# A change to a kernel

A Trainium2 kernel in raw Bass. Each change is traced through the code before it is run; then its result is given, and at the end why.

## The inputs

From the reference program:

~~~python
kernel_name = 'mk_conv_attn_hybrid_d2_conv_nchw256_a6ef21'
~~~

The reference program's inputs, by name, type and shape:

~~~text
x: float32 [4, 256, 64, 64]
L0_conv_Wq: float32 [256, 256]
L0_conv_bq: float32 [256]
L0_conv_Wk: float32 [256, 256]
L0_conv_bk: float32 [256]
L0_conv_Wv: float32 [256, 256]
L0_conv_bv: float32 [256]
L0_conv_Wo: float32 [256, 256]
L0_conv_bo: float32 [256]
L1_attn_Wp: float32 [128, 256]
L1_attn_bp: float32 [128]
L1_attn_Wg: float32 [1, 128]
L1_ffn_router_w: float32 [8, 256]
L1_ffn_w1: float32 [8, 256, 256]
L1_ffn_b1: float32 [8, 256]
L1_ffn_w2: float32 [8, 256, 256]
L1_ffn_b2: float32 [8, 256]
~~~

## The kernel

This version passes the check below. Parts that the changes do not touch are left out, as marked.

~~~python
import concourse.bass as bass
from concourse import mybir
from contextlib import ExitStack
LAG = {"N": -2, "A": -1, "V": -1, "B": 0, "C": 1, "D": 2, "E": 3, "S": 4}
EVERY = {}
def stage_runs(stage, at, blocks):
    return 0 <= at < blocks and at % EVERY.get(stage, 1) == 0
def stage_count(stage, at, blocks):
    return -(-min(max(at, 0), blocks) // EVERY.get(stage, 1))
class Iteration:
    def __init__(self, base, off, blocks):
        self.base, self.off, self.blocks = base, off, blocks
    def runs(self, stage):
        if self.base is not None:
            return True
        return stage_runs(stage, self.off - LAG[stage], self.blocks)
    def block(self, stage):
        at = self.off - LAG[stage]
        return at if self.base is None else self.base * 2 + at
    def pair(self, stage, back=0):
        at = (self.off - LAG[stage] - back) // 2
        return at if self.base is None else self.base + at
    def parity(self, stage):
        return (self.off - LAG[stage]) % 2
    def before(self):
        return Iteration(self.base, self.off - 1, self.blocks)
    def after(self):
        return Iteration(self.base, self.off + 1, self.blocks)
class Signal:
    def __init__(self, sem, order):
        self.sem, self.order = sem, order.split()
# ... lines 32 to 48 left out
    def wait(self, eng, it, event):
        if it.runs(event[0]):
            eng.wait_ge(self.sem, self.count(it, event))
# ... lines 52 to 55 left out
def hybrid(nc, x, wqT, wkT, wvT, wo, bq, bk, bv, bo, wpT, bp, wg, rwT, w1, b1, w2, b2, out):
# ... lines 57 to 64 left out
    P = 128
    NI, C, H, W = x.shape
    CC = C // P
    HW = H * W
    NT = NI * HW
    ROWS = 8
    BT = ROWS * W
    KT = BT // P
    IB = H // ROWS
    NB = NI * IB
# ... lines 75 to 79 left out
    A = wpT.shape[1]
    E = rwT.shape[1]
    WIN = 64
    SCALE = float(C) ** -0.5
    EPS, TOKEN_EPS = 1e-5, 1e-5
    FAR = 1e30
    CAP = NT + BT
    NJ = 2 * NT // BT + E
# ... lines 88 to 90 left out
    xv = x.rearrange("i (c p) h w -> p c i (h w)", p=P)
    ov = out.rearrange("i (c p) h w -> p c i (h w)", p=P)
    ctx = ExitStack()
    with ctx:
        def sb(name, shape, dt=f32):
            return ctx.enter_context(nc.sbuf_tensor(name, shape, dt))
        def sem(name):
            return ctx.enter_context(nc.semaphore(name))
        def sig(name, order):
            return Signal(sem(name), order)
        residual_v = nc.dram_tensor("residual", [NB, P, KT * C], f32).ap()
        sent = nc.dram_tensor("sent", [ROOM, C + 2], f32).ap()
        blanks = nc.dram_tensor("blanks", [E * BT, C + 2], f32).ap()
# ... lines 104 to 110 stand in the diff
        edge = sb("edge", [P, 1])
        halves = sb("halves", [P, 2, 4])
        expert_ids = sb("expert_ids", [P, E])
        wqk2 = sb("wqk2", [P, 2, CC, C], f32r)
# ... lines 115 to 117 left out
        band_prev = sb("band_prev", [P, P], f32r)
        r_bias = sb("r_bias", [P, CC, 1])
        q_const = sb("q_const", [P, 1])
        o_bias = sb("o_bias", [P, CC, 1])
# ... lines 122 to 128 stand in the diff
        band = sb("band", [P, 2, 2, CC, (ROWS + 2) * W], f32r)
        blank = sb("blank", [P, 1, C])
        b2_all = sb("b2_all", [P, E, C])
        b1_all = sb("b1_all", [P, E, CC])
        places = sb("places", [P, NB * KT])
        XROWS = 3
        raw = sb("raw", [P, XROWS, CC, BT + 2 * W])
# ... lines 136 to 141 left out
        base = sb("base", [P, 1, E])
        base0 = sb("base0", [P, 1, E])
        m_bank = [ctx.enter_context(nc.psum_tensor(f"m_bank{i}", [P, 512], f32)) for i in range(4)]
        s_bank = [ctx.enter_context(nc.psum_tensor(f"s_bank{i}", [P, 512], f32)) for i in range(2)]
        t_bank = ctx.enter_context(nc.psum_tensor("t_bank", [P, 512], f32))
        o_bank = ctx.enter_context(nc.psum_tensor("o_bank", [P, 512], f32))
# ... lines 148 to 153 stand in the diff
        wqk = pb("wqk", [P, CC, C])
        wvo = pb("wvo", [P, CC, C + 2])
        wq_s = pb("wq_s", [P, CC, C])
        wk_s = pb("wk_s", [P, CC, C])
        wv_s = pb("wv_s", [P, CC, C])
        wo_s = pb("wo_s", [P, CC, C])
        bq_s = pb("bq_s", [P, CC, 1])
        bk_s = pb("bk_s", [P, CC, 1])
        bv_s = pb("bv_s", [P, CC, 1])
        bo_s = pb("bo_s", [P, CC, 1])
# ... lines 164 to 176 stand in the diff
        x_seen = [sem(f"x_seen{i}") for i in range(XR)]
        x_done = [sem(f"x_done{i}") for i in range(XR)]
        pool_const = sem("pool_const")
        dve_const = sem("dve_const")
# ... lines 181 to 189 stand in the diff
            img, row, slot = blk // IB, blk % IB, blk % XROWS
            for at, n, r in ((W, BT, row * ROWS), (0, W, (row * ROWS + H - 1) % H),
# ... lines 192 to 197 stand in the diff
                for dst, src in ((wq_s, wqT), (wk_s, wkT), (wv_s, wvT), (wo_s, wo), (wp_s, wpT), (rw_s, rwT)):
                    eng.dma_start(dst[:, :, :], src.rearrange("(c p) n -> p c n", p=P)).then_inc(w_in, 16)
                for dst, src in ((bq_s, bq), (bk_s, bk), (bv_s, bv), (bo_s, bo)):
                    eng.dma_start(dst[:, :, :], src.unsqueeze(2)).then_inc(w_in, 16)
                eng.dma_start(bp_s[:, :], bp).then_inc(w_in, 16)
                eng.dma_start(wg_s[:, :], wg).then_inc(w_in, 16)
# ... lines 204 to 217 stand in the diff
                done = 0
# ... lines 219 to 221 left out
                eng.memset(group[:, :], 0.125).then_inc(pool_const, 1)
                done += 1
                eng.wait_ge(pool_const, done)
                eng.memset(halves[:, :, :], -0.5).then_inc(pool_const, 1)
                done += 1
                eng.wait_ge(pool_const, done)
                eng.memset(ones[:, :], 1.0).then_inc(pool_const, 1)
# ... lines 229 to 248 left out
                eng.affine_select(out=ident[:, :], in_=ident[:, :], compare_op=ALU.not_equal, fill=1.0,
                                  base=0, pattern=[[-1, P]], channel_multiplier=1).then_inc(pool_const, 1)
                done += 1
                eng.wait_ge(pool_const, done)
                gv = group[:, :].rearrange("p (a b) -> p a b", b=8)
                eng.affine_select(out=gv, in_=gv, compare_op=ALU.is_ge, fill=0.0,
                                  base=0, pattern=[[-8, P // 8], [0, 8]], channel_multiplier=1).then_inc(pool_const, 1)
                done += 1
                eng.wait_ge(pool_const, done)
                eng.affine_select(out=earlier[:, :], in_=onesb[:, :], compare_op=ALU.is_gt, fill=0.0,
                                  base=0, pattern=[[1, P]], channel_multiplier=-1).then_inc(pool_const, 1)
                done += 1
                eng.wait_ge(pool_const, done)
                eng.affine_select(out=cur_s[:, :], in_=ones[:, :], compare_op=ALU.is_ge, fill=0.0,
                                  base=0, pattern=[[1, P]], channel_multiplier=-1).then_inc(pool_const, 1)
                done += 1
                eng.wait_ge(pool_const, done)
                eng.affine_select(out=prev_s[:, :], in_=ones[:, :], compare_op=ALU.is_ge, fill=0.0,
                                  base=WIN - 1 - P, pattern=[[-1, P]], channel_multiplier=1).then_inc(pool_const, 1)
# ... lines 268 to 275 left out
                eng.affine_select(out=gv, in_=gv, compare_op=ALU.is_ge, fill=0.0,
                                  base=7, pattern=[[8, P // 8], [0, 8]], channel_multiplier=-1).then_inc(pool_const, 1)
                done += 1
                eng.wait_ge(pool_const, done)
                eng.affine_select(out=cur_s[:, :], in_=cur_s[:, :], compare_op=ALU.is_ge, fill=0.0,
                                  base=WIN - 1, pattern=[[-1, P]], channel_multiplier=1).then_inc(pool_const, 1)
# ... lines 282 to 289 left out
                eng.memset(far[0:W, 3, :], FAR).then_inc(pool_const, 1)
                done += 1
                eng.wait_ge(pool_const, done)
                eng.memset(far[W:P, 0, :], FAR).then_inc(pool_const, 1)
# ... lines 294 to 296 left out
                for two, whole in ((wqk2, wqk), (wvo2, wvo)):
# ... lines 298 to 307 stand in the diff
                eng.wait_ge(dve_const, 1)
                def product(bank, cols, lhs, rhs):
                    for d in range(CC):
                        last = eng.matmul(bank[:, cols], lhs(d), rhs(d), start=(d == 0), stop=(d == CC - 1))
                    return last
                for c in range(CC):
                    cs = slice(c * P, c * P + P)
                    product(m_bank[c], slice(0, C), lambda d: wq_s[:, d, cs], lambda d: wk_s[:, d, :])
                    product(m_bank[c], slice(C, C + 1), lambda d: wk_s[:, d, cs], lambda d: bq_s[:, d, :])
                    product(m_bank[c], slice(C + 1, C + 2), lambda d: wq_s[:, d, cs], lambda d: bk_s[:, d, :])
                    product(m_bank[2 + c], slice(0, C), lambda d: wv_s[:, d, cs], lambda d: wo_s[:, d, :])
# ... lines 319 to 330 stand in the diff
                eng.wait_ge(kept, 1)
# ... lines 332 to 338 left out
                eng.activation(q_const[:, :], s_bank[0][:, 0:1], ACT.Copy, scale=-SCALE).then_inc(folded, 1)
# ... lines 340 to 344 left out
            def _(eng):
                for c in range(CC):
                    last = eng.memset(wvo[:, c, C + 1:C + 2], 0.0)
# ... lines 348 to 406 stand in the diff
                eng.tensor_copy(far2[:, 0:REAL].rearrange("p (a b) -> p a b", b=W), far[:, :, 1:W + 1])
# ... lines 408 to 419 stand in the diff
        sm = lb("sm", [P, 2, NBR])
# ... lines 421 to 428 left out
        TT = 4
        tt = lb("tt", [P, TT, KT, C])
# ... lines 431 to 459 left out
        jvec = lb("jvec", [P, NJ])
# ... lines 461 to 471 stand in the diff
        split_h = sem("split_h")
# ... lines 473 to 483 left out
        orders = [" ".join(j for j in JOBS if bank_of[j] == i) for i in range(4)]
# ... lines 485 to 487 left out
        s_taken = [sig(f"s_taken{i}", f"BS{i} BS{i + 2}") for i in range(2)]
# ... lines 489 to 507 left out
        sum_ready = sig("sum_ready", "DR")
# ... lines 509 to 514 left out
        sum_out = [sem(f"sum_out{i}") for i in range(TT)]
        scattered = [sem(f"scattered{i}") for i in range(2)]
        cleared = sem("cleared")
        def alone(eng, *waits):
            for s, v in waits:
                eng.wait_ge(s, v)
            eng.sem_inc(passed, 1)
        def iterations(eng, body):
            for off in range(-2, NB + 4):
                body(Iteration(None, off, NB))
        def value_slot(blk, j):
# ... lines 526 to 531 stand in the diff
        w1l, w2l = w1_s, w2_s
# ... lines 533 to 540 left out
        def lower_parts(eng, e):
            eng.wait_ge(split_h, e + 1)
            eng.tensor_tensor(w1l[:, e, :, :], w1_s[:, e, :, :].bitcast(f32), w1h[:, e, :, :].bitcast(f32),
                              ALU.subtract)
            eng.tensor_tensor(w2l[:, e, :, :], w2_s[:, e, :, :].bitcast(f32), w2h[:, e, :, :].bitcast(f32),
                              ALU.subtract).then_inc(split, 1)
        def blank_rows(eng, rows, number, landed):
            to = rows.rearrange("(p k) c -> p k c", k=KT)
            eng.dma_start(to[:, :, 0:C], blank[:, :, :].broadcast_to([P, KT, C])).then_inc(landed, 16)
            eng.dma_start(to[:, :, C:C + 2], tail_id[:, number, :, :]).then_inc(landed, 16)
        def fill_tail(eng, e):
            row = eng.value_load(tail_i[0:1, e:e + 1], min_val=0, max_val=E * CAP)
            eng.dma_start(sent[bass.ds(row, BT), :].rearrange("(p k) c -> p (k c)", k=KT),
                          blanks[e * BT:(e + 1) * BT, :].rearrange("(p k) c -> p (k c)", k=KT)).then_inc(tails, 16)
        with nc.Block() as block:
# ... lines 556 to 562 stand in the diff
                        halo_ready.wait(eng, two, "Nhalo")
                        xb_ready.wait(eng, it.before(), "Axb")
                        load_rows(eng, two.block("N") + XROWS)
# ... lines 566 to 580 left out
                    if 0 <= e - E < SPARE:
# ... lines 582 to 597 stand in the diff
            @block.tensor
            def _(eng):
                eng.wait_ge(prepared, 1)
# ... lines 601 to 613 left out
                def logits(it, k):
# ... lines 615 to 618 left out
                    s_taken[k % 2].wait_before(eng, it, f"BS{k}")
                    bank = s_bank[k % 2]
# ... lines 621 to 658 left out
                def queries(it, co):
# ... lines 660 to 662 left out
                    bank = begin(it, f"AR{co}")
                    end(exact(bank[:, :], lambda h, c: wqk2[:, h, c, co * P:(co + 1) * P],
                              lambda h, c: band[:, par, h, c, W:W + BT]), f"AR{co}")
                def window(it, k):
# ... lines 667 to 669 left out
                    bank = begin(it, job)
# ... lines 671 to 678 left out
                def gate_product(it):
                    moved(it, "Ctr01")
                    moved(it, "Ctr23")
                    bank = begin(it, "Cproj")
# ... lines 683 to 686 left out
                def gates(it):
                    moved(it, "Cproj")
                    bank = begin(it, "Cgate")
# ... lines 690 to 693 left out
                def router(it):
                    moved(it, "Dtr01")
                    moved(it, "Dtr23")
                    bank = begin(it, "Drouter")
                    for k in range(KT):
# ... lines 699 to 704 stand in the diff
                    bank = begin(it, "Epos")
                    for k in range(KT):
                        for j in range(k + 1):
                            eng.matmul(bank[:, k * E:(k + 1) * E], (earlier if j == k else onesb)[:, :],
                                       chosen[:, j, :], start=(j == 0), stop=(j == k))
                    for k in range(KT):
                        last = eng.matmul(bank[:, KT * E:KT * E + E], onesb[:, :], chosen[:, k, :],
                                          start=(k == 0), stop=(k == KT - 1))
                    end(last, "Epos")
# ... lines 714 to 720 left out
                def tokens_turned(it, k0):
                    ln2_step.wait(eng, it, "Dtn")
                    transposed(it, f"Dtr{k0}{k0 + 1}",
# ... lines 724 to 729 stand in the diff
                        logits(it, 1)
                    if a:
                        for j in range(0 if it.runs("V") else 1, 2):
# ... lines 733 to 777 left out
                        window(it, 3)
                    if b:
                        weigh(it, 2)
                        weigh(it, 3)
                iterations(eng, body)
            @block.scalar
            def _(eng):
                eng.wait_ge(prepared, 1)
                eng.wait_ge(cleared, 5)
                def take(it, job, out_, in_=None, func=ACT.Copy, **k):
                    i = bank_of[job]
                    full[i].wait(eng, it, job)
                    src = m_bank[i][:, 0:out_.free_size()] if in_ is None else in_
                    eng.activation(out_, src, func, **k).then_inc(taken[i].sem, 1)
                def upper(it, job, event, out_, in_=None, func=ACT.Copy, **k):
                    i = bank_of[job]
                    full[i].wait(eng, it, job)
                    eng.activation(out_, m_bank[i][:, :] if in_ is None else in_, func, **k).then_inc(high.sem, 1)
                def expo(it, k):
                    s_taken[k % 2].wait(eng, it, f"BS{k}")
                    eng.activation(ex[:, k % 2, :], sm[:, k % 2, :], ACT.Exp,
                                   bias=lowest[:, k:k + 1], scale=-1.0,
# ... lines 800 to 813 left out
                def query_taken(it, co):
                    upper(it, f"AR{co}", f"Ah{co}", rT[:, it.parity("A"), 0, co, :], func=ACT.Identity,
                          bias=r_bias[:, co, :])
# ... lines 817 to 822 left out
                def gated_rows(it):
                    ln1_step.wait(eng, it, "Cms1")
                    wx_ready.wait(eng, it.before(), "Cwx3")
                    for k in range(KT):
                        last = eng.activation(xn1[:, k, 0:C], tt[:, it.block("C") % TT, k, :], ACT.Identity,
                                              bias=mean_rs[:, k:k + 1], scale=rs[:, 0, k:k + 1])
# ... lines 829 to 841 stand in the diff
                        s_full[1].wait(eng, it, "BS3")
# ... lines 843 to 860 left out
                def x_biased(it):
                    par, slot = it.parity("A"), it.block("A") % XROWS
                    for cc in range(CC):
                        last = eng.activation(xb[:, par, cc, :], raw[:, slot, cc, W:W + BT], ACT.Identity,
                                              bias=o_bias[:, cc, :])
# ... lines 866 to 936 left out
            def _(eng):
# ... lines 938 to 982 left out
                        last = eng.tensor_scalar(tn[:, pd, k, 0:C], tt[:, it.block("D") % TT, k, :], mv4[:, 1, k, 0:1],
                                                 rs[:, 1, k:k + 1], ALU.subtract, ALU.mult)
                    done(ln2_step, last)
                def query_bias(it):
                    at_ = it.after()
                    for i in range(2):
                        s_taken[i].wait(eng, at_.before(), f"BS{i + 2}")
                    for j in range(1, VC):
                        taken[bank_of[f"AV{j}"]].wait(eng, at_.before(), f"AV{j}")
                    taken[bank_of["VV0"]].wait(eng, at_.before(), "VV0")
# ... lines 993 to 1018 left out
                def tokens(it, k):
                    rden_ready.wait(eng, it, f"Brd{k}")
                    blk = it.block("B")
                    if k == 0 and blk >= TT:
                        eng.wait_ge(sum_out[blk % TT], blk // TT * 16)
# ... lines 1024 to 1027 left out
                    eng.scalar_tensor_tensor(tt[:, blk % TT, k, :], o_bank[:, 0:C], rden[:, k:k + 1],
                                             xt[:, k, :], ALU.mult, ALU.add).then_inc(t_ready.sem, 1)
# ... lines 1030 to 1060 left out
                    gate_step.wait(eng, it, "Cg1")
                    done(gate_step, eng.reciprocal(gg[:, :], gg[:, :]))
# ... lines 1063 to 1068 stand in the diff
                    for k in range(KT):
                        last = eng.max(best[:, k, :], logit[:, k, :])
# ... lines 1071 to 1086 left out
                def placed(it):
# ... lines 1088 to 1092 left out
                    eng.tensor_tensor(base[:, 0, :], base[:, 0, :], m_bank[i][:, KT * E:KT * E + E],
                                      ALU.add).then_inc(route.sem, 1)
                    route.wait(eng, it, "Ebase")
                    eng.sem_inc(taken[i].sem, 1)
                def sending(it):
                    pe, blk = it.parity("E"), it.block("E")
# ... lines 1099 to 1117 left out
                    step(it, route, "Eps", eng.tensor_tensor(psum2[:, :, :], p12[:, :, 0:1], p12[:, :, 1:2],
                                                             ALU.add))
                    step(it, route, "Epm", eng.tensor_scalar(psum2[:, :, :], psum2[:, :, :], 1e-12, None,
                                                             ALU.max))
# ... lines 1122 to 1127 stand in the diff
                        mask(it, 0)
                    if c:
                        t_ready.wait(eng, it.before(), "Bt3")
                        statistics(it, 0)
# ... lines 1132 to 1138 left out
                        variance(it, 0)
                    if b:
# ... lines 1141 to 1149 stand in the diff
                        choices(it)
                    if a:
# ... lines 1152 to 1157 left out
                        sending(it)
                    if b:
# ... lines 1160 to 1170 stand in the diff
                        opened(it)
# ... lines 1172 to 1198 left out
                    if c:
                        taken[bank_of["Cwin3"]].wait(eng, it, "Cwin3")
                        statistics(it, 1)
# ... lines 1202 to 1207 stand in the diff
                    n[0] += 1
# ... lines 1209 to 1229 left out
                eng.reduce_sum(expert_f[:, :], past[:, :, :], AX.X)
                follow(eng.reduce_sum(row_f[:, :], hops[:, :, :], AX.X))
                follow(eng.scalar_tensor_tensor(row_f[:, :], jvec[:, :], float(BT), row_f[:, :], ALU.mult, ALU.add))
# ... lines 1233 to 1239 stand in the diff
                eng.wait_ge(prepared, 1)
                eng.wait_ge(cleared, 5)
                eng.iota(jvec[:, :], pattern=[[1, NJ]], base=0, channel_multiplier=0,
# ... lines 1243 to 1246 left out
                def power(it, n):
                    ln = (ln1_step, ln2_step)[n]
                    ln.wait(eng, it, ("Cve1", "Dve2")[n])
                    eng.tensor_tensor(rs[:, n, :], ve[:, n, :], halves[:, 0, 0:KT], ALU.pow).then_inc(root.sem, 1)
# ... lines 1251 to 1259 left out
                def summed(it):
                    rows = tt[:, it.block("D") % TT, :, :]
                    ln2_step.wait(eng, it, "Dtn")
                    eng.tensor_tensor(rows, rows, tn[:, it.parity("D"), :, 0:C], ALU.add).then_inc(sum_ready.sem, 1)
                def halo_rows(it):
                    blk = it.block("N")
                    slot = blk % XROWS
                    last_band = it
                    waits = [(x_in[slot], blk // XROWS * 48 + 48)]
# ... lines 1269 to 1281 stand in the diff
                    band_high.wait(eng, it.before(), "Nbh")
                    for cc in range(CC):
                        last = eng.tensor_tensor(band[:, par, 1, cc, :], normed[:, cc, :],
                                                 band[:, par, 0, cc, :].bitcast(f32), ALU.subtract)
                    last.then_inc(band_ready.sem, 1)
                def body(it):
# ... lines 1288 to 1293 left out
                    if d:
# ... lines 1295 to 1305 stand in the diff
        loop2 = ExitStack()
        def eb(name, shape, dt=f32):
            return loop2.enter_context(nc.sbuf_tensor(name, shape, dt))
        XIN = 3
        YB = 3
# ... lines 1311 to 1322 left out
        LAG.update(L=-3, X=-2, H=0, Y=1)
# ... lines 1324 to 1346 left out
        with nc.Block() as block:
            @block.sync
            def _(eng):
                eng.wait_ge(spares, 32 * SPARE)
                eng.wait_ge(tails, 16 * E)
                def body(it):
                    if it.runs("L"):
# ... lines 1354 to 1360 left out
                        eng.dma_start(xin[:, slot, :, :].rearrange(flat), rows_of(sent, row))\
                           .then_inc(rows_in[slot], 16)
                tiles_loop(eng, NJ, body)
            @block.gpsimd
            def _(eng):
                def body(it):
                    if it.runs("Y"):
                        slot = it.block("Y") % YB
                        alone(eng, (dest_int.sem, dest_int.count(it, "Yd")),
                              *((y.sem, y.count(it, f"Yt{i}")) for i, y in enumerate(y_taken)))
                        for k in range(KT):
                            eng.indirect_dma_start(
                                answers, bass.IndirectOffsetOnAxis(dest_i[:, slot, k:k + 1], 0),
                                yy[:, slot, k, :], None).then_inc(rows_out[slot], 16)
                tiles_loop(eng, NJ, body)
                for i in range(YB):
                    eng.wait_ge(rows_out[i], 16 * KT * ((NJ - i + YB - 1) // YB))
# ... lines 1378 to 1506 left out
        LAG.update(G=-1, K=0)
        loop3 = ExitStack()
        def cb(name, shape, dt=f32):
            return loop3.enter_context(nc.sbuf_tensor(name, shape, dt))
# ... lines 1511 to 1625 left out
~~~

## The check

Each version is built for the chip and then run in the instruction-level simulator with its race detector on. The run must end, and the outputs must be finite and agree with the reference within bounds. A version can fail by a data race, a semaphore race, a deadlock, NaN or inf, wrong values, a read of memory that it has not written, or a refusal by the build. The simulator fills memory that was never written with NaN and refuses most reads of bytes that still belong to an earlier tile.

## Change 1, to the kernel above

~~~diff
--- before.py
+++ after.py
@@ -104,7 +104,6 @@
         answers = nc.dram_tensor("answers", [2 * NT + 2 * (E + SPARE) * BT, C], f32).ap()
         ident = sb("ident", [P, P])
         group = sb("group", [P, P])
-        ones = sb("ones", [P, P])
         onesb = sb("onesb", [P, P], bf16)
         earlier = sb("earlier", [P, P], bf16)
         far2 = sb("far2", [P, NBR])
@@ -122,7 +121,13 @@
         wp_s = sb("wp_s", [P, CC, A])
         bp_s = sb("bp_s", [P, 1])
         wg_s = sb("wg_s", [P, 1])
-        tab = sb("tab", [P, 6, CC, NB])
+        stats = sb("stats", [P, CC, NB, 6])
+        s_all = sb("s_all", [P, CC, NI])
+        b_all = sb("b_all", [P, CC, NI])
+        mv = sb("mv", [P, CC, 2])
+        g1 = sb("g1", [P, CC])
+        g2 = sb("g2", [P, CC])
+        g3 = sb("g3", [P, CC])
         w1_s = sb("w1_s", [P, E, CC, C], f32r)
         w2_s = sb("w2_s", [P, E, CC, C], f32r)
         rT = sb("rT", [P, 2, 2, CC, BT], f32r)
@@ -148,6 +153,7 @@
         prep = ExitStack()
         def pb(name, shape, dt=f32):
             return prep.enter_context(nc.sbuf_tensor(name, shape, dt))
+        ones = pb("ones", [P, P])
         far = pb("far", [P, 4, PW])
         cur_s = pb("cur_s", [P, P])
         prev_s = pb("prev_s", [P, P])
@@ -164,13 +170,6 @@
         bqb = pb("bqb", [P, CC, P])
         XR = 8
         xs = pb("xs", [P, XR, CC, BT])
-        stats = pb("stats", [P, CC, NB, 6])
-        mv = pb("mv", [P, CC, NI, 2])
-        g1 = pb("g1", [P, CC, NI])
-        g2 = pb("g2", [P, CC, NI])
-        g3 = pb("g3", [P, CC, NI])
-        s_all = pb("s_all", [P, CC, NI])
-        b_all = pb("b_all", [P, CC, NI])
         w_in = sem("w_in")
         x_in = [sem(f"x_in{i}") for i in range(XROWS)]
         w_experts = sem("w_experts")
@@ -181,9 +180,10 @@
         fold = sem("fold")
         folded = sem("folded")
         kept = sem("kept")
-        d0 = sem("d0")
+        scale_step = sem("scale_step")
         g_sum = sem("g_sum")
         roots = sem("roots")
+        scaled_images = sem("scaled_images")
         prepared = sem("prepared")
         passed = sem("passed")
         def load_rows(eng, blk):
@@ -192,6 +192,49 @@
                              (W + BT, W, (row * ROWS + ROWS) % H)):
                 src = xv[:, :, bass.ds(img, 1), bass.ds(r * W, n)]
                 eng.dma_start(raw[:, slot, :, at:at + n], src).then_inc(x_in[slot], 16)
+        AHEAD = 14
+        EARLY = AHEAD - IB - 2
+        def seen_at(img, blk):
+            return img * IB - AHEAD + blk
+        def block_means(eng, img):
+            for c in range(CC):
+                last = eng.bn_aggr(mv[:, c, :], stats[:, c, img * IB:(img + 1) * IB, :].rearrange("p a b -> p (a b)"))
+            last.then_inc(scale_step, 1)
+            eng.wait_ge(scale_step, img * 10 + 1)
+            eng.tensor_copy(g1[:, :], mv[:, :, 0]).then_inc(scale_step, 1)
+        def group_product(eng, img, n, bank):
+            eng.wait_ge(scale_step, img * 10 + (2, 5)[n])
+            return eng.matmul(bank[:, 64 + 32 * n:64 + 32 * n + CC], group[:, :], (g1, g3)[n][:, :],
+                              start=True, stop=True)
+        def group_spread(eng, img, bank):
+            if img == 0:
+                eng.wait_ge(g_sum, 1)
+            eng.tensor_tensor(g2[:, :], g1[:, :], bank[:, 64:64 + CC], ALU.subtract).then_inc(scale_step, 1)
+            eng.wait_ge(scale_step, img * 10 + 3)
+            eng.tensor_tensor(g2[:, :], g2[:, :], g2[:, :], ALU.mult).then_inc(scale_step, 1)
+            eng.wait_ge(scale_step, img * 10 + 4)
+            eng.tensor_tensor(g3[:, :], g2[:, :], mv[:, :, 1], ALU.add).then_inc(scale_step, 1)
+        def group_variance(eng, img, bank):
+            if img == 0:
+                eng.wait_ge(g_sum, 2)
+            eng.tensor_scalar(g2[:, :], bank[:, 96:96 + CC], EPS, None, ALU.add).then_inc(scale_step, 1)
+        def group_root(eng, img, n):
+            eng.wait_ge(scale_step, img * 10 + (6, 9)[n])
+            g = (g2, g3)[n]
+            eng.tensor_tensor(g[:, :], g[:, :], halves[:, 0, 0:CC], ALU.pow).then_inc(roots, 1)
+        def channel_variance(eng, img):
+            eng.wait_ge(roots, img * 2 + 1)
+            eng.tensor_tensor(g3[:, :], g2[:, :], g2[:, :], ALU.mult).then_inc(scale_step, 1)
+            eng.wait_ge(scale_step, img * 10 + 7)
+            eng.tensor_tensor(g3[:, :], g3[:, :], mv[:, :, 1], ALU.mult).then_inc(scale_step, 1)
+            eng.wait_ge(scale_step, img * 10 + 8)
+            eng.tensor_scalar(g3[:, :], g3[:, :], EPS, None, ALU.add).then_inc(scale_step, 1)
+        def image_scales(eng, img):
+            eng.wait_ge(roots, img * 2 + 2)
+            eng.tensor_tensor(s_all[:, :, img], g3[:, :], g2[:, :], ALU.mult).then_inc(scale_step, 1)
+            eng.wait_ge(scale_step, img * 10 + 10)
+            eng.scalar_tensor_tensor(b_all[:, :, img], g1[:, :], -1.0, s_all[:, :, img], ALU.mult, ALU.mult)\
+               .then_inc(scaled_images, 1)
         with nc.Block() as block:
             @block.sync
             def _(eng):
@@ -204,14 +247,11 @@
                 for i in range(XR):
                     eng.dma_start(xs[:, i, :, :], xv[:, :, i // IB, i % IB * BT:(i % IB + 1) * BT])\
                        .then_inc(x_seen[i], 16)
-                if NI > 1:
-                    with eng.Fori(1, NI) as img:
-                        for i in range(XR):
-                            eng.wait_ge(x_done[i], img)
-                            eng.dma_start(xs[:, i, :, :],
-                                          xv[:, :, bass.ds(img, 1), i * BT:(i + 1) * BT])\
-                               .then_inc(x_seen[i], 16)
-                for blk in range(XROWS):
+                load_rows(eng, 0)
+                for i in range(EARLY):
+                    eng.wait_ge(x_done[i], 1)
+                    eng.dma_start(xs[:, i, :, :], xv[:, :, 1, i * BT:(i + 1) * BT]).then_inc(x_seen[i], 16)
+                for blk in range(1, XROWS):
                     load_rows(eng, blk)
             @block.gpsimd
             def _(eng):
@@ -298,10 +338,8 @@
                     last = eng.tensor_tensor(two[:, 1, :, :], whole[:, :, :], two[:, 0, :, :].bitcast(f32),
                                              ALU.subtract)
                 last.then_inc(folded, 1)
-                eng.wait_ge(d0, 6)
-                eng.tensor_tensor(g2[:, :, :], g2[:, :, :], halves[:, :, 0:NI], ALU.pow).then_inc(roots, 1)
-                eng.wait_ge(d0, 9)
-                eng.tensor_tensor(g3[:, :, :], g3[:, :, :], halves[:, :, 0:NI], ALU.pow).then_inc(roots, 1)
+                for n in range(2):
+                    group_root(eng, 0, n)
             @block.tensor
             def _(eng):
                 eng.wait_ge(w_in, 16 * 12)
@@ -319,12 +357,8 @@
                     product(m_bank[2 + c], slice(C, C + 1), lambda d: wo_s[:, d, cs], lambda d: bv_s[:, d, :])
                 product(s_bank[0], slice(0, 1), lambda d: bqb[:, d, :], lambda d: bk_s[:, d, :]).then_inc(fold, 1)
                 eng.wait_ge(pool_const, 22)
-                eng.wait_ge(d0, 2)
-                eng.matmul(s_bank[1][:, 0:CC * NI], group[:, :], g1[:, :, :].rearrange("p a b -> p (a b)"),
-                           start=True, stop=True).then_inc(g_sum, 1)
-                eng.wait_ge(d0, 5)
-                eng.matmul(s_bank[1][:, 32:32 + CC * NI], group[:, :], g3[:, :, :].rearrange("p a b -> p (a b)"),
-                           start=True, stop=True).then_inc(g_sum, 1)
+                for n in range(2):
+                    group_product(eng, 0, n, s_bank[1]).then_inc(g_sum, 1)
             @block.scalar
             def _(eng):
                 eng.wait_ge(w_in, 16 * 12)
@@ -348,59 +382,6 @@
                 last.then_inc(kept, 1)
                 eng.wait_ge(w_in, 16 * 12)
                 eng.tensor_copy(bqb[:, :, :], bq_s[:, :, :].broadcast_to([P, CC, P])).then_inc(dve_const, 1)
-                for i in range(XR):
-                    eng.wait_ge(x_seen[i], 16)
-                    for c in range(CC):
-                        last = eng.bn_stats(stats[:, c, i, :], xs[:, i, c, :])
-                    last.then_inc(x_done[i], 1)
-                if NI > 1:
-                    with eng.Fori(1, NI) as img:
-                        for i in range(XR):
-                            eng.wait_ge(x_seen[i], img * 16 + 16)
-                            for c in range(CC):
-                                last = eng.bn_stats(stats[:, c, bass.ds(img * IB + i, 1), :], xs[:, i, c, :])
-                            last.then_inc(x_done[i], 1)
-                eng.wait_ge(x_done[XR - 1], NI)
-                for c in range(CC):
-                    for i in range(NI):
-                        last = eng.bn_aggr(mv[:, c, i, :], stats[:, c, i * IB:(i + 1) * IB, :].rearrange("p a b -> p (a b)"))
-                last.then_inc(d0, 1)
-                eng.wait_ge(d0, 1)
-                eng.tensor_copy(g1[:, :, :], mv[:, :, :, 0]).then_inc(d0, 1)
-                eng.wait_ge(g_sum, 1)
-                gm = s_bank[1][:, 0:CC * NI].rearrange("p (a b) -> p a b", a=CC)
-                gv = s_bank[1][:, 32:32 + CC * NI].rearrange("p (a b) -> p a b", a=CC)
-                eng.tensor_tensor(g2[:, :, :], g1[:, :, :], gm, ALU.subtract).then_inc(d0, 1)
-                eng.wait_ge(d0, 3)
-                eng.tensor_tensor(g2[:, :, :], g2[:, :, :], g2[:, :, :], ALU.mult).then_inc(d0, 1)
-                eng.wait_ge(d0, 4)
-                eng.tensor_tensor(g3[:, :, :], g2[:, :, :], mv[:, :, :, 1], ALU.add).then_inc(d0, 1)
-                eng.wait_ge(g_sum, 2)
-                eng.tensor_scalar(g2[:, :, :], gv, EPS, None, ALU.add).then_inc(d0, 1)
-                eng.wait_ge(roots, 1)
-                eng.tensor_tensor(g3[:, :, :], g2[:, :, :], g2[:, :, :], ALU.mult).then_inc(d0, 1)
-                eng.wait_ge(d0, 7)
-                eng.tensor_tensor(g3[:, :, :], g3[:, :, :], mv[:, :, :, 1], ALU.mult).then_inc(d0, 1)
-                eng.wait_ge(d0, 8)
-                eng.tensor_scalar(g3[:, :, :], g3[:, :, :], EPS, None, ALU.add).then_inc(d0, 1)
-                eng.wait_ge(roots, 2)
-                eng.tensor_tensor(s_all[:, :, :], g3[:, :, :], g2[:, :, :], ALU.mult).then_inc(d0, 1)
-                eng.wait_ge(d0, 10)
-                eng.scalar_tensor_tensor(b_all[:, :, :], g1[:, :, :], -1.0, s_all[:, :, :], ALU.mult, ALU.mult).then_inc(d0, 1)
-                eng.wait_ge(d0, 11)
-                for c in range(CC):
-                    for kind in range(3):
-                        for half, src in ((0, s_all), (1, b_all)):
-                            last = eng.tensor_copy(
-                                tab[:, 2 * kind + half, c, :].rearrange("p (i b) -> p i b", b=IB),
-                                src[:, c, :].unsqueeze(2).broadcast_to([P, NI, IB]))
-                last.then_inc(d0, 1)
-                eng.wait_ge(d0, 12)
-                tv = tab[:, :, :, :].rearrange("p k c (i b) -> p k c i b", b=IB)
-                for k in range(2):
-                    for c in range(CC):
-                        eng.memset(tv[:, 2 + k, c, :, 0], 0.0)
-                        eng.memset(tv[:, 4 + k, c, :, IB - 1], 0.0)
                 eng.wait_ge(pool_const, 22)
                 eng.tensor_copy(band_cur[:, :], cur_s[:, :])
                 eng.tensor_copy(band_prev[:, :], prev_s[:, :])
@@ -408,12 +389,30 @@
                 eng.tensor_copy(far2[:, REAL:REAL + 4], far[:, :, 0])
                 eng.tensor_copy(far2[:, REAL + 4:NBR], far[:, :, PW - 1])
                 eng.tensor_reduce(edge[:, :], far[:, :, 0:PW:PW - 1], AX.XY, ALU.min)
+                eng.tensor_scalar(base[:, 0, :], base0[:, 0, :], float(CAP), None, ALU.mult)
+                for i in range(XR + EARLY):
+                    eng.wait_ge(x_seen[i % XR], i // XR * 16 + 16)
+                    for c in range(CC):
+                        last = eng.bn_stats(stats[:, c, i, :], xs[:, i % XR, c, :])
+                    last.then_inc(x_done[i % XR], 1)
+                    if i == XR - 1:
+                        eng.wait_ge(x_done[i], 1)
+                        block_means(eng, 0)
+                group_spread(eng, 0, s_bank[1])
+                group_variance(eng, 0, s_bank[1])
+                channel_variance(eng, 0)
+                image_scales(eng, 0)
                 eng.wait_ge(folded, 3)
-                eng.tensor_scalar(base[:, 0, :], base0[:, 0, :], float(CAP), None, ALU.mult).then_inc(prepared, 1)
+                eng.wait_ge(scaled_images, 1)
+                eng.sem_inc(prepared, 1)
         prep.close()
         loop1 = ExitStack()
         def lb(name, shape, dt=f32):
             return loop1.enter_context(nc.sbuf_tensor(name, shape, dt))
+        xs1 = lb("xs1", [P, 2, CC, BT])
+        xs1_in = [sem(f"xs1_in{i}") for i in range(2)]
+        xs1_done = [sem(f"xs1_done{i}") for i in range(2)]
+        SEEN = [(img, blk) for img in range(1, NI) for blk in range(IB) if seen_at(img, blk) >= -2]
         normed = lb("normed", [P, CC, (ROWS + 2) * W])
         xb = lb("xb", [P, 2, CC, BT])
         vv = lb("vv", [P, 2 * VC, C + 2])
@@ -461,11 +460,11 @@
         count = lb("count", [P, E])
         counti = lb("counti", [P, E], i32)
         tiles_of = lb("tiles_of", [P, E])
-        upto = lb("upto", [P, E, E])
+        upto = normed[:, 0, NJ * E:NJ * E + E * E].rearrange("p (a b) -> p a b", b=E)
         ends = lb("ends", [P, E])
-        past = lb("past", [P, NJ, E])
+        past = normed[:, 0, 0:NJ * E].rearrange("p (a b) -> p a b", b=E)
         hop = lb("hop", [P, E])
-        hops = lb("hops", [P, NJ, E])
+        hops = normed[:, 1, 0:NJ * E].rearrange("p (a b) -> p a b", b=E)
         row_f = lb("row_f", [P, NJ])
         tables = sem("tables")
         split = sem("split")
@@ -526,6 +525,9 @@
             if j == 0 and blk % IB:
                 blk, j = blk - 1, VC - 1
             return blk % 2 * VC + j
+        def image_of(it, back):
+            at_ = it.off + back
+            return at_ // IB if at_ % IB == 0 and 0 < at_ // IB < NI else None
         def column(ap, at):
             return ap[:, at:at + 1] if isinstance(at, int) else ap[:, bass.ds(at, 1)]
         flat = "p a b -> p (a b)"
@@ -556,7 +558,18 @@
             @block.sync
             def _(eng):
                 eng.wait_ge(prepared, 1)
+                def store_rows(it):
+                    blk = it.block("D")
+                    sum_ready.wait(eng, it, "DR")
+                    eng.dma_start(residual_v[bass.ds(blk, 1), :, :], tt[:, blk % TT, :, :].rearrange(flat))\
+                       .then_inc(sum_out[blk % TT], 16)
                 def body(it):
+                    for n, (img, blk) in enumerate(SEEN):
+                        if it.off == max(seen_at(img, blk) - 1, -2):
+                            if n >= 2:
+                                eng.wait_ge(xs1_done[n % 2], n // 2)
+                            eng.dma_start(xs1[:, n % 2, :, :], xv[:, :, img, blk * BT:(blk + 1) * BT])\
+                               .then_inc(xs1_in[n % 2], 16)
                     two = it.before().before()
                     if two.runs("N") and two.block("N") + XROWS < NB:
                         main_ready.wait(eng, two, "Nmain")
@@ -582,16 +595,14 @@
                         at_ = E * CAP + (e - E) * BT
                         blank_rows(eng, sent[at_:at_ + BT, :], e, spares)
                     prior = it.before()
-                    if prior.runs("D"):
-                        blk = prior.block("D")
-                        sum_ready.wait(eng, prior, "DR")
-                        eng.dma_start(residual_v[bass.ds(blk, 1), :, :], tt[:, blk % TT, :, :].rearrange(flat))\
-                           .then_inc(sum_out[blk % TT], 16)
+                    if prior.runs("D") and prior.block("D") < NB - 1:
+                        store_rows(prior)
                 iterations(eng, body)
                 eng.wait_ge(tables, 1)
                 eng.wait_ge(blanked, 32 * E)
                 for e in range(E // 2):
                     fill_tail(eng, e)
+                store_rows(Iteration(None, NB - 1 + LAG["D"], NB))
                 for i in range(TT):
                     eng.wait_ge(sum_out[i], 16 * (NB // TT))
                 eng.wait_ge(w_late, 32)
@@ -699,6 +710,9 @@
                         for cc in range(CC):
                             last = eng.matmul(bank[:, k * E:(k + 1) * E], tnT[:, cc, k * P:(k + 1) * P],
                                               rw_s[:, cc, :], start=(cc == 0), stop=(cc == CC - 1))
+                    for n in range(2):
+                        if image_of(it, 6 - n):
+                            last = group_product(eng, image_of(it, 6 - n), n, bank)
                     end(last, "Drouter")
                 def positions(it):
                     route.wait(eng, it, "EM")
@@ -724,6 +738,15 @@
                                lambda k, cc: tn[:, it.parity("D"), k, cc * P:(cc + 1) * P], k0, False)
                 def body(it):
                     a, b, c, d, e = (it.runs(s) for s in "ABCDE")
+                    if it.off > NB:
+                        if d:
+                            tokens_turned(it, 0)
+                            tokens_turned(it, 2)
+                        if e:
+                            positions(it)
+                        if d:
+                            router(it)
+                        return
                     if b:
                         x_turned(it, 0)
                         logits(it, 0)
@@ -829,13 +852,15 @@
                     last.then_inc(xn1_ready.sem, 1)
                 def main_rows(it):
                     blk = it.block("N")
-                    slot = blk % XROWS
+                    slot, img = blk % XROWS, blk // IB
                     eng.wait_ge(x_in[slot], blk // XROWS * 48 + 48)
+                    if blk % IB == 0:
+                        eng.wait_ge(scaled_images, img + 1)
                     band_ready.wait(eng, it, "Abl")
                     for cc in range(CC):
                         last = eng.activation(
                             normed[:, cc, W:W + BT], raw[:, slot, cc, W:W + BT], ACT.Identity,
-                            bias=column(tab[:, 1, cc, :], blk), scale=column(tab[:, 0, cc, :], blk))
+                            bias=b_all[:, cc, img:img + 1], scale=s_all[:, cc, img:img + 1])
                     last.then_inc(main_ready.sem, 1)
                 def band_upper(it):
                     if it.runs("B"):
@@ -1063,6 +1088,10 @@
                 def best_of(it):
                     i = bank_of["Drouter"]
                     full[i].wait(eng, it, "Drouter")
+                    if image_of(it, 6):
+                        group_spread(eng, image_of(it, 6), m_bank[i])
+                    if image_of(it, 5):
+                        group_variance(eng, image_of(it, 5), m_bank[i])
                     eng.tensor_copy(logit[:, :, :].rearrange(flat), m_bank[i][:, 0:KT * E])\
                        .then_inc(taken[i].sem, 1)
                     alone(eng, (taken[i].sem, taken[i].count(it, "Drouter")))
@@ -1122,6 +1151,15 @@
                     step(it, route, "Epi", eng.reciprocal(psum2[:, :, :], psum2[:, :, :]))
                     done(route, eng.tensor_tensor(mix[:, bass.ds(blk * KT, KT), :], p12[:, :, :],
                                                   psum2[:, :, :].broadcast_to([P, KT, 2]), ALU.mult))
+                def x_seen_blocks(it):
+                    for n, (img, blk) in enumerate(SEEN):
+                        if it.off == seen_at(img, blk):
+                            eng.wait_ge(xs1_in[n % 2], n // 2 * 16 + 16)
+                            for c in range(CC):
+                                last = eng.bn_stats(stats[:, c, img * IB + blk, :], xs1[:, n % 2, c, :])
+                            last.then_inc(xs1_done[n % 2], 1)
+                            if blk == IB - 1:
+                                eng.wait_ge(xs1_done[n % 2], n // 2 + 1)
                 def body(it):
                     a, b, c, d, e = (it.runs(s) for s in "ABCDE")
                     if b:
@@ -1141,9 +1179,6 @@
                         mask(it, 1)
                     if d:
                         scaled(it)
-                    if it.off == NB + 1:
-                        for x in range(0, 2):
-                            lower_parts(eng, x)
                     if c:
                         mean_scaled(it)
                     if e:
@@ -1160,11 +1195,12 @@
                         sum_turned(it, 1)
                         tokens(it, 0)
                         mask(it, 3)
+                    if it.off == NB + 1:
+                        for x in range(0, 2):
+                            lower_parts(eng, x)
                     if d:
                         best_of(it)
-                    if it.off == NB + 1:
-                        for x in range(2, 4):
-                            lower_parts(eng, x)
+                    x_seen_blocks(it)
                     if b:
                         sum_turned(it, 2)
                     if c:
@@ -1202,6 +1238,12 @@
                         aggregates(it, 1)
                     if b:
                         tokens(it, 3)
+                    if image_of(it, 4):
+                        channel_variance(eng, image_of(it, 4))
+                    if image_of(it, 3):
+                        image_scales(eng, image_of(it, 3))
+                    if image_of(it, 7):
+                        block_means(eng, image_of(it, 7))
                 iterations(eng, body)
                 n = [0]
                 def follow(ins):
@@ -1233,7 +1275,7 @@
                 follow(eng.tensor_scalar(expert_f[:, :], expert_f[:, :], float(E - 1), None, ALU.min))
                 eng.tensor_copy(expert_i[:, :], expert_f[:, :])
                 follow(eng.tensor_copy(row_i[:, :], row_f[:, :]))
-                for e in range(4, E):
+                for e in range(2, E):
                     lower_parts(eng, e)
             @block.gpsimd
             def _(eng):
@@ -1269,13 +1311,17 @@
                     if last_band.runs("A"):
                         waits.append((band_ready.sem, band_ready.count(last_band, "Abl")))
                     alone(eng, *waits)
-                    for kind, at_ in ((0, 0), (2, W + BT)):
+                    img = blk // IB
+                    if blk % IB == 0:
+                        eng.wait_ge(scaled_images, img + 1)
+                    for border, at_ in ((0, 0), (IB - 1, W + BT)):
                         for cc in range(CC):
-                            last = eng.tensor_scalar(
-                                normed[:, cc, at_:at_ + W], raw[:, slot, cc, at_:at_ + W],
-                                column(tab[:, 2 + kind, cc, :], blk),
-                                column(tab[:, 3 + kind, cc, :], blk),
-                                ALU.mult, ALU.add)
+                            if blk % IB == border:
+                                last = eng.memset(normed[:, cc, at_:at_ + W], 0.0)
+                            else:
+                                last = eng.tensor_scalar(normed[:, cc, at_:at_ + W], raw[:, slot, cc, at_:at_ + W],
+                                                         s_all[:, cc, img:img + 1], b_all[:, cc, img:img + 1],
+                                                         ALU.mult, ALU.add)
                     last.then_inc(halo_ready.sem, 1)
                 def band_lower(it):
                     par = it.parity("A")
@@ -1295,11 +1341,17 @@
                         power(it, 1)
                     if c:
                         power(it, 0)
+                    for i in range(2):
+                        at_ = it.off + 4 - i
+                        if at_ % IB == 0 and 0 < at_ // IB < NI:
+                            group_root(eng, at_ // IB, i)
                     if d:
-                        summed(it)
+                        if it.block("D") < NB - 1:
+                            summed(it)
                     if n:
                         halo_rows(it)
                 iterations(eng, body)
+                summed(Iteration(None, NB - 1 + LAG["D"], NB))
                 for i in range(2):
                     eng.wait_ge(scattered[i], 32 * KT * (NB // 2))
         loop1.close()
~~~

### Trace

1. Hunks in order.
 - `ones` moves from `sb` to `pb`. `tab` goes; `stats`, `s_all`, `b_all`, `mv`, `g1..g3` become kernel-long, with `mv` and `g*` for one image.
 - `d0` becomes `scale_step`; `scaled_images` is new. Helpers `block_means` to `image_scales` are added.
 - Sync loads only blocks 0..XR+EARLY-1 into `xs`. GpSimd, tensor and vector prologues handle image 0 only; `prepared` comes from `sem_inc`.
 - `xs1` (2 slots) gets its own semaphores. `upto`, `past`, `hops` alias `normed`.
 - Sync gains `store_rows`, with the last block's store deferred. Tensor gains group products in "Drouter" and a short body for `it.off > NB`.
 - Scalar and GpSimd scale from `s_all`/`b_all`. Vector gains spreads, variances, `x_seen_blocks`; `lower_parts` moves. GpSimd defers the last `summed`.

2. Shapes. The name says nchw256, so C=256 and CC=2 are likely. XR=8 is indexed `i // IB` and the old loop used `i * BT` for one image, so IB=8. H=64; W is likely 64, so BT=512 and KT=4. The kernel uses `i // XR`, consistent with IB = XR = 8. AHEAD=14, EARLY=14-8-2=4.

3. Prologue loads. `xs[i]` for i=0..3 is reloaded after `x_done[i] >= 1` with image 1 blocks 0..3, raising `x_seen[i]` to 32. Vector runs i=0..11, waiting `i // 8 * 16 + 16`: 16 for i<8, 32 for 8..11, and writes `stats[:, c, 8..11]`, which are image 1 blocks 0..3. If NI were 1 this would be out of bounds, but NB and the pipeline suggest NI of 2 or more. Two DMAs on one `x_seen[i]` are separated by `x_done`, which the first full count precedes.

4. Is `xs` free before `prep.close()`? The bn_stats reads precede the vector's `sem_inc`, and the Block end follows. `lb` tensors reuse that space afterwards; the old code depended on the same boundary, and the loop engines wait on `prepared`. The increment is now a sequencer instruction: an increment there may fire before earlier engine instructions end. Preceding it are waits `scaled_images >= 1` and `folded >= 3`. Which writes are still uncovered: `band_cur`, `band_prev`, `far2`, `edge`, `base`. These come before a long chain of waited DVE instructions. VectorE is a strict FIFO queue, and the last `scaled_images` increment is attached to a later instruction that waited on several completions. The old code's increment on the `base` instruction covered them by the same FIFO reasoning. bn_stats for i=8..11 likewise precede it, so this closes on the queue: `block_means`, `group_spread` and so on are after them.

5. Counting `scale_step`. Image 0: bn_aggr 1, copy 2, subtract 3, mult 4, add 5, variance 6, channel 7, 8, 9, s_all 10. So 10 per image, and `scaled_images` one. `block_means` waits `img*10+1`, product n=0 `+2`, n=1 `+5`, root `+6` and `+9`, `+10` before b_all. All agree. Roots: two per image, waits `img*2+1`, `+2`. Agree.

6. In the prologue `block_means(0)` runs at i=7, then i=8..11. `bn_aggr` has a wait on `x_done[7] >= 1`; stats of earlier blocks are earlier in FIFO. `x_done[7]` goes only to 1, fine. `group_spread` reads `g1` written at scale_step 2; g_sum 1 implies the product, which waited on 2. `mv[:, :, 1]` was covered at 1. `group_variance` overwrites g2, whose last reader is g3's add (step 5), and g_sum 2 waited on 5. In `channel_variance`, g3 is overwritten after PE read it (g_sum 2 complete) and g2 by roots 1. Good.

7. PSUM bank `s_bank[1]`: columns 64..65 and 96..97. The second product uses start=True while DVE may read columns 64..65 of the same bank. It waits on scale_step 5, reached after the subtract (3). No overlap.

8. The loop schedule. `image_of(it, back)` fires when it.off+back = 8·img. For img 1: block_means at off 1 (back 7), product 0 and spread at off 2 (back 6), product 1 and variance at off 3 (back 5), root 0 and channel variance at off 4, root 1 and image scales at off 5. Stage N of block 8 is at off 8-2=6, where `main_rows` waits `scaled_images >= 2`. Block 7 of image 1 is seen at `8-14+7 = 1`, and `x_seen_blocks` sits before `block_means` in the same body. Good.

9. SEEN for img 1: blocks with `-6+blk >= -2`, so blk 4..7, at off -2..1. Blocks 0..3 were preloaded. For img 2: seen_at=2..9, all eight; block_means at off 9. One block each iteration with no overlap (img1 ends at 1, img2 begins at 2). n runs consecutively with off: n=off+2. Sync loads at max(seen-1,-2): n=0 and n=1 both at off -2, n=2 at off -1. n>=2 waits `xs1_done[n%2] >= n//2`: for n=2, slot 0, done 1 after n=0. Good. Vector waits `n//2*16+16`; slot DMA in flight one at a time.

10. Is Drouter running at off 2 and 3? Stage D has LAG 2, so D runs at off 2 on. At off 2 D's block 0 runs: `router(it)` present. Good. For the last image NI-1: product offs 8·img-6, -5, within D range. In `router`, waiting on scale_step 12 for image 1: copies done at vector off 1. The PE wait at off 2 depends on vector's previous body, so no cycle. Product 1 at off 3 waits 15, made by `best_of` at off 2. Root 0 at off 4 waits 16, made at off 3. Channel variance at off 4 waits root 3; GpSimd's body at off 4 needs power, which depends on earlier vector steps of the same body. `group_root` comes after `power(it,0)`, needing "Cve1", before the end of the vector body. If `summed` or `halo_rows` precede it there would be a worry; they come after.

11. Root 1 at off 5 waits 19, from channel_variance at the end of vector off 4. Image scales at off 5 end. Then GpSimd `halo_rows` at off 6 waits `scaled_images` 2. Does the vector body at off 5's end need GpSimd or scalar at off 6? Not seen: channel_variance needs GpSimd at off 4. Scalar `main_rows` at off 6 waits the vector's end of off 5. `main_rows` ordering in scalar body is hidden, but `it` offsets only look back.

12. Does GpSimd need `main_rows` done before halo? `halo_rows` and the wait `scaled_images`: in order, harmless. Sequencer `scaled_images` wait precedes the reads; s_all itself was waited at step 10 by b_all's producer, so both arrays are covered.

13. Bank "Drouter" columns: logits use 0..KT*E-1. E=8 gives 32; columns 64..65 and 96..97 are clear of it if KT*E <= 64. Start=True per k and cc chains complete before the group products. The vector reads at `group_spread` follow `full[i]`. The `taken` increment is attached to the `logit` copy, after the spread and variance in FIFO; `group_spread` also waits scale_step. Is the variance read complete before `taken`? It precedes the copy on VectorE. Two products at one off (6 and 5) need 8·a-6 = 8·b-5: never. The increment on `last` sits on the last matmul, and PE completes in program order.

14. `g_sum` waits only for img 0; others rely on `full[i]`. `group_spread` overwrites g2, earlier read by image_scales of the prior image, whose completion is... s_all reading g2 at step 10 was waited. `block_means` overwrites `g1` at off 9, read by b_all at off 5, incrementing `scaled_images`; the DVE wait `img*10+1` just before the copy is on the increment of a `bn_aggr` issued after b_all, so it covers this same-engine write-after-read. GpSimd group_root reads g2/g3 and roots cover it. `block_means` overwrites `mv`, last read at step 8; covered. For image 1 at off 1 `g1` was read by image 0's b_all, covered by `scaled_images >= 1`. For image 2, DVE waits between cover FIFO order.

15. Does `block_means` wait for bn_stats of earlier blocks? `xs1_done[n%2] >= n//2+1` for the last block; the previous block is one iteration back. Block 7 of image 1 has n=3: done[1] >= 2. Count 2 after n=1 and n=3. Good. The earlier ones are FIFO on DVE with many waited instructions between.

16. Aliasing of `normed`: past occupies row 0 columns 0..NJ*E-1, upto after it. NJ=2NT/BT+E = 2NB+8. With NB=16, NJ=40, 320+64=384; with NB=32, NJ=72, 576+64=640, exactly (ROWS+2)*W = 640. Fits. Writers follow the loop; `normed` last writers are Scalar main_rows and GpSimd halo_rows for block NB-1, at off NB-3, last readers the band split at stage A, off NB-2. The vector tail runs after off NB+3 and has long depended on B to E of later blocks, which depend on A. Does the detector see an ordering from GpSimd's `Abl` subtract? PE waits `band_ready` for its matmuls, whose results the vector consumes. Closed by that transitive chain, with the PE lines left out.

17. Does the tail's `n`/`tables` depend on the deferred stores? `store_rows` for NB-1 sits after `fill_tail`, waiting `sum_ready`; GpSimd's `summed(Iteration(None, NB-1+2, NB))` runs after its iterations. Iteration's D block is NB-1; `ln2_step` Dtn reached. Count `sum_out` remains NB//TT per slot, waited after. Who else waits on "DR"? Vector `tokens` waits `sum_out` at blk>=TT for blk-4: never NB-1. No cycle, unless `fill_tail` needs GpSimd, which it does not visibly; `tables` comes from the vector tail. `blanked` is on sync or others and unaffected by summed.

18. PE short body for `it.off > NB`: off NB+1 has C? C's LAG is 1, so C runs blocks to NB at off 1..NB; at NB+1, C is off, D runs block NB-1, E block NB-2. At NB+2 E runs. The order is tr(0), tr(2), positions, router. `positions` waits "EM" of block NB-2, from vector off NB+1. Does vector need router's output before `choices`? In vector, `choices`-type E lines and `placed` come in the middle, `best_of` later. Bank sharing is the question: if Epos and a Dtr job share a bank, the `orders` string, built from JOBS order, must match issue order. JOBS is left out and not changed; only begin/moved counts enforce order. `begin` waits for the previous job of that bank in order; the old body's printed portion does not show where positions stood. A swap would need a same-bank pair issued against JOBS, and no printed line shows that.

19. Vector `lower_parts` moved: x=0,1 before `best_of`; 2..E-1 in the tail. `split` counts remain E in e order; the increments for the waits `split_h >= e+1` come from an unseen engine unaltered. `w1l` aliases `w1_s`, in place. Is there a deadlock if split_h depended on something in the tail? Its producer is not printed.

20. Space: `tab` (6·2·NB·4 bytes) goes, `ones` 512 bytes moves out, `xs1` adds 2·2·512·4 = 8 KiB to loop1, while `upto`, `past`, `hops` free about 256+2·NJ·32 bytes (4.9 KiB for NJ=72). The stats move adds 48·NB bytes to kernel-long space (1.5 KiB at NB=32), against `tab` 48·NB freed: equal. Loop1 grows net about 3 KiB less `ones` 512 bytes; the full total cannot be formed.

21. Operand legality: group product rhs `g1[:, :]` fp32 with group fp32; DVE ops take one PSUM input; `pow` with `halves[:, 0, 0:CC]`, 2 of 4 columns. Memset on `normed` by GpSimd is SBUF. `halves` is kernel-long; GpSimd wrote it. `ones` as `pb` is read only by affine_selects printed.

22. Weighing: counts, slots and banks agree, and waits look back by one iteration. The riskiest access is the `normed` alias in the vector tail, closed by the chain through PE; the residual risks are loop1 space and JOBS order, both hidden. The forecast is a pass.

Verdict before the run: it passes the check (chance of passing: 73 in 100).

### Result

The version passed the check. It also gave the right result on a Trainium2 chip.

## Why change 1 passed

A near version failed with a data race:

~~~text
PsumBankConflict: PSUM bank conflict (core 0): DVE READ(s_bank1) and the earlier PE WRITE(s_bank1) both use PSUM bank 5, partitions 0-31, and nothing orders them: the earlier instruction is PE instruction #409 and engine DVE is only synchronized with PE instructions through #393.
Prior Instruction I-1231 :  PE Matmult out=[dt.float32@s_bank1_set:[[512, 128], [1, 256]]] in=[dt.float32r@band_set+3328:[[5120, 128], [1, 256]], dt.float32r@rT_set+3712:[[4096, 128], [1, 128]]] start_tensor_calc=False stop_tensor_calc=True tile_size=(128, 128) tile_position=(0, 0)  update:S[s_full1]++1
[cut]
~~~

From that version to this one (the hunks that bear on the fault; 4 others are left out):

~~~diff
--- before.py
+++ after.py
@@ -203,18 +203,20 @@
             eng.wait_ge(scale_step, img * 10 + 1)
             eng.tensor_copy(g1[:, :], mv[:, :, 0]).then_inc(scale_step, 1)
-        def group_product(eng, img, n):
+        def group_product(eng, img, n, bank):
             eng.wait_ge(scale_step, img * 10 + (2, 5)[n])
-            eng.matmul(s_bank[1][:, 320 + 32 * n:320 + 32 * n + CC], group[:, :], (g1, g3)[n][:, :],
-                       start=True, stop=True).then_inc(g_sum, 1)
-        def group_spread(eng, img):
-            eng.wait_ge(g_sum, img * 2 + 1)
-            eng.tensor_tensor(g2[:, :], g1[:, :], s_bank[1][:, 320:320 + CC], ALU.subtract).then_inc(scale_step, 1)
+            return eng.matmul(bank[:, 64 + 32 * n:64 + 32 * n + CC], group[:, :], (g1, g3)[n][:, :],
+                              start=True, stop=True)
+        def group_spread(eng, img, bank):
+            if img == 0:
+                eng.wait_ge(g_sum, 1)
+            eng.tensor_tensor(g2[:, :], g1[:, :], bank[:, 64:64 + CC], ALU.subtract).then_inc(scale_step, 1)
             eng.wait_ge(scale_step, img * 10 + 3)
             eng.tensor_tensor(g2[:, :], g2[:, :], g2[:, :], ALU.mult).then_inc(scale_step, 1)
             eng.wait_ge(scale_step, img * 10 + 4)
             eng.tensor_tensor(g3[:, :], g2[:, :], mv[:, :, 1], ALU.add).then_inc(scale_step, 1)
-        def group_variance(eng, img):
-            eng.wait_ge(g_sum, img * 2 + 2)
-            eng.tensor_scalar(g2[:, :], s_bank[1][:, 352:352 + CC], EPS, None, ALU.add).then_inc(scale_step, 1)
+        def group_variance(eng, img, bank):
+            if img == 0:
+                eng.wait_ge(g_sum, 2)
+            eng.tensor_scalar(g2[:, :], bank[:, 96:96 + CC], EPS, None, ALU.add).then_inc(scale_step, 1)
         def group_root(eng, img, n):
             eng.wait_ge(scale_step, img * 10 + (6, 9)[n])
@@ -706,4 +711,7 @@
                             last = eng.matmul(bank[:, k * E:(k + 1) * E], tnT[:, cc, k * P:(k + 1) * P],
                                               rw_s[:, cc, :], start=(cc == 0), stop=(cc == CC - 1))
+                    for n in range(2):
+                        if image_of(it, 6 - n):
+                            last = group_product(eng, image_of(it, 6 - n), n, bank)
                     end(last, "Drouter")
                 def positions(it):
@@ -795,8 +803,4 @@
                         weigh(it, 2)
                         weigh(it, 3)
-                    for n in range(2):
-                        if (it.off + 6 - n) % IB == 0 and 0 < (it.off + 6 - n) // IB < NI:
-                            s_taken[1].wait(eng, it, "BS3")
-                            group_product(eng, (it.off + 6 - n) // IB, n)
                 iterations(eng, body)
             @block.scalar
@@ -1085,4 +1089,8 @@
                     i = bank_of["Drouter"]
                     full[i].wait(eng, it, "Drouter")
+                    if image_of(it, 6):
+                        group_spread(eng, image_of(it, 6), m_bank[i])
+                    if image_of(it, 5):
+                        group_variance(eng, image_of(it, 5), m_bank[i])
                     eng.tensor_copy(logit[:, :, :].rearrange(flat), m_bank[i][:, 0:KT * E])\
                        .then_inc(taken[i].sem, 1)
@@ -1153,13 +1161,6 @@
                             if blk == IB - 1:
                                 eng.wait_ge(xs1_done[n % 2], n // 2 + 1)
-                def image_of(it, back):
-                    at_ = it.off + back
-                    return at_ // IB if at_ % IB == 0 and 0 < at_ // IB < NI else None
                 def body(it):
                     a, b, c, d, e = (it.runs(s) for s in "ABCDE")
-                    if image_of(it, 5):
-                        group_spread(eng, image_of(it, 5))
-                    if image_of(it, 4):
-                        group_variance(eng, image_of(it, 4))
                     if b:
                         mask(it, 0)
~~~

The easiest place to break is the PSUM traffic that now runs in the main loop: TensorE writes group sums and VectorE reads them, in a bank that other jobs reuse.

The near version put the sums in `s_bank[1]`, columns 320 and 352. TensorE issued `group_product` at the end of one body, and VectorE ran `group_spread` at the start of its next body, waiting only on `g_sum`. That wait said nothing about later TensorE writes to the bank. The message reports a DVE read of `s_bank1` against PE #409, with DVE synchronized only through #393. The PE write covers 256 columns from the bank's start and updates `s_full1`, so it is likely a `logits` matmul meeting a group read. The columns are disjoint; the bank is what conflicts.

This version puts the products inside the "Drouter" job. `end(last, "Drouter")` follows them, `full[i].wait(eng, it, "Drouter")` precedes both reads, and `taken[i].sem` rises only on the later `logit` copy. The job's own handshake therefore brackets the reads.

The deciding rule is in the message (same bank and partitions, nothing ordering them). The Trainium skill's PSUM page agrees: engines are kept apart by bank and quadrant, not by address.

The trace in hindsight. Step 13 decided it: products before the "Drouter" signal, reads before the `taken` increment.

Step 18, "C runs blocks to NB", is false: the last block is NB-1. Step 20, "4.9 KiB for NJ=72", is false: 256 + 2·72·32 = 4864 bytes, or 4.75 KiB. Step 4 places `block_means` after the `bn_stats` of i=8..11, which is false: it is issued at i=7, before them, as step 6 says; `group_spread` does come after them. Step 1 says that the vector prologue handles image 0 only, which is false: it also runs `bn_stats` on the first four blocks of image 1, as step 3 says. None of these changes the finding.

Step 22 names the `normed` alias as riskiest, while the near run broke on PSUM.

Steps 2, 13, 16 and 20 guess at C, E or NB. Steps 11, 16, 18, 19 and 21 rest on left-out lines. For the tested shapes the simulator result settles the doubts on space, job order and the alias; the chip run shows a right result.

To carry over. When small products are moved into a pipelined loop and borrow a PSUM bank, check that the bank's own handshake holds off its next writer until the new reads are done, even if columns are disjoint. A semaphore that only announces the product does not do that.
